# A change to a kernel

A Trainium2 kernel in Tile for eight cores. Each change is traced through the code before it is run; then its result is given, and at the end why.

## The inputs

From the reference program:

~~~python
kernel_name = 'mk_conv_preact_d1_conv_nhwc64_9be2af'
_drawn_inputs = setup_float32
def setup_float32(seed: int = 0):
    np.random.seed(seed)
    _w = jnp.asarray
    def _rec_inputs():
        import jax
        import jax.numpy as jnp
        _gk = jax.random.key(0)
        x = -0.0001246 + 0.9999 * jax.random.normal(jax.random.fold_in(_gk, 1), (8192, 9, 9, 64), jnp.float32)
        return x
    x = _rec_inputs()
    def _L0_conv_setup():
        import jax, jax.numpy as jnp
        import numpy as np
        WS, STRIDE, GRID, HW = (3, 2, 4, 9)
        HEADS, HEAD_DIM, DIM = (4, 16, 64)
        INNER = HEADS * HEAD_DIM
        BATCH = 8192
        _RI = (np.arange(GRID) * STRIDE)[:, None] + np.arange(WS)[None, :]
        _coords = np.array([[x, y] for x in range(WS) for y in range(WS)])
        _REL = _coords[None, :, :] - _coords[:, None, :] + (WS - 1)
        key = jax.random.key(0)
        ks = jax.random.split(key, 6)
        return {'x': jax.random.normal(ks[0], (BATCH, HW, HW, DIM), jnp.float32), 'w_qkv': jax.random.normal(ks[1], (3 * INNER, DIM), jnp.float32) * 0.05, 'pos_embedding': jax.random.normal(ks[2], (2 * WS - 1, 2 * WS - 1), jnp.float32), 'w1': jax.random.normal(ks[3], (DIM // 2, INNER), jnp.float32) * 0.05, 'b1': jnp.zeros((DIM // 2,), jnp.float32), 'ln_g': jnp.ones((DIM // 2,), jnp.float32), 'ln_b': jnp.zeros((DIM // 2,), jnp.float32), 'w2': jax.random.normal(ks[4], (DIM, DIM // 2), jnp.float32) * 0.05, 'b2': jnp.zeros((DIM,), jnp.float32)}
    _L0_conv_all = _L0_conv_setup()
    _L0_conv_in = {k: v for k, v in _L0_conv_all.items() if k in ('w_qkv', 'pos_embedding', 'w1', 'b1', 'ln_g', 'ln_b', 'w2', 'b2', )}
    del _L0_conv_all
    return {
        "x": x,
        "L0_conv_w_qkv": _L0_conv_in["w_qkv"],
        "L0_conv_pos_embedding": _L0_conv_in["pos_embedding"],
        "L0_conv_w1": _L0_conv_in["w1"],
        "L0_conv_b1": _L0_conv_in["b1"],
        "L0_conv_ln_g": _L0_conv_in["ln_g"],
        "L0_conv_ln_b": _L0_conv_in["ln_b"],
        "L0_conv_w2": _L0_conv_in["w2"],
        "L0_conv_b2": _L0_conv_in["b2"],
    }
def setup_float32(seed=0):
    import zlib
    import numpy as np
    out = dict(_drawn_inputs(seed))
    spreads = {'L0_conv_b1': (0.0, 0.1),
     'L0_conv_ln_g': (1.0, 0.2),
     'L0_conv_ln_b': (0.0, 0.442),
     'L0_conv_b2': (0.0, 0.1)}
    factors = {}
    for name, (base, spread) in spreads.items():
        noise = np.random.default_rng([zlib.crc32(name.encode()), seed]).standard_normal(out[name].shape)
        drawn = base * np.exp(spread * noise) if base else spread * noise
        out[name] = jnp.asarray(drawn.astype(out[name].dtype))
    for name, factor in factors.items():
        out[name] = (out[name] * factor).astype(out[name].dtype)
    return out
def setup_inputs():
    return {k: jnp.asarray(v).astype(jnp.bfloat16) for k, v in setup_float32(0).items()}
~~~

## The kernel

This version passes the check below.

~~~python
import numpy as np
import concourse.bass as bass
from concourse import mybir
from concourse.libnrt import PhysicalAddress
from concourse.replica_groups import get_dma_mask_from_physical, logical_to_physical_core_id
BF = mybir.dt.bfloat16
F32 = mybir.dt.float32
ACT = mybir.ActivationFunctionType
ALU = mybir.AluOpType
AX = mybir.AxisListType
NCORE = 8
T = 128
NT = 8
BLK = 32
SAFE_LO = 2.0 ** -40
SAFE_HI = 2.0 ** 60
BIAS_MAX = 40.0
def input_shard_spec():
    return {}
def _consts():
    c = {}
    c["ident"] = np.eye(128, dtype=np.float32)
    p = np.arange(128)
    sec, ch = p // 64, p % 64
    same = (ch[:, None] // 2 == ch[None, :] // 2).astype(np.float32)
    c["gsum0"] = same * (sec[:, None] == 0)
    c["gsum1"] = same
    blk = (p[:, None] // 32 == p[None, :] // 32).astype(np.float32)
    c["mean32"] = blk / 32.0
    c["cent32"] = np.eye(128, dtype=np.float32) - blk / 32.0
    z = np.zeros((108, 8, 32), np.float32)
    for m in range(8):
        for h in range(4):
            z[27 * h:27 * h + 27, m, 8 * h + m] = 1.0
    c["zden"] = z.reshape(108, 256)
    oh = np.zeros((25, 36, 27), np.float32)
    mk = np.zeros((27, 36), np.float32)
    for gx in range(4):
        for r in range(3):
            for s in range(3):
                col = gx * 9 + r * 3 + s
                for rj in range(3):
                    for sj in range(3):
                        j = rj * 9 + 2 * gx + sj
                        oh[(rj - r + 2) * 5 + (sj - s + 2), col, j] = 1.0
                        mk[j, col] = 1.0
    c["oneh"] = oh.reshape(25, 972)
    c["wmask"] = mk
    w = np.zeros((128, 9, 2, 2, 2, 2), np.float32)
    for q in range(128):
        hd = q % 64
        for i in range(9):
            rs = (64 * i + hd) % 9
            r, s = rs // 3, rs % 3
            for dr in range(2):
                for ds in range(2):
                    yp, xp = r - 2 * dr, s - 2 * ds
                    if yp in (0, 1) and xp in (0, 1) and not (dr == 0 and r == 2) and not (ds == 0 and s == 2):
                        w[q, i, dr, ds, yp, xp] = 1.0
    c["w1mask"] = w.reshape(128, 144)
    return c
class K:
    pass
def _setup(tc, nc, ins, k, pool, spool, pp, dpool):
    cn = _consts()
    def const(name):
        a = cn[name]
        d = nc.inline_tensor(a, name="cst_" + name)
        t = pool.tile(list(a.shape), BF, name="c_" + name)
        nc.gpsimd.dma_start(out=t[:], in_=d[:, :])
        return t
    k.ident = const("ident")
    k.gsum0 = const("gsum0")
    k.gsum1 = const("gsum1")
    k.mean32 = const("mean32")
    cent = const("cent32")
    k.zden = const("zden")
    oneh = const("oneh")
    wmask = const("wmask")
    w1mask = const("w1mask")
    wq, w1, w2 = ins["L0_conv_w_qkv"], ins["L0_conv_w1"], ins["L0_conv_w2"]
    wqs = pool.tile([64, 3, 64], BF, name="wqs")
    nc.sync.dma_start(out=wqs[:], in_=wq[:, :].rearrange("(t o) c -> o t c", t=3))
    k.wbd = []
    for t in range(3):
        pt = pp.tile([128, 2, 1024], BF, name="ptw", tag="g")
        nc.tensor.transpose(pt[0:64, 0, 0:64], wqs[:, t, :], k.ident[0:64, 0:64])
        nc.tensor.transpose(pt[64:128, 0, 0:64], wqs[:, t, :], k.ident[0:64, 0:64])
        wb = pool.tile([128, 128], BF, name=f"wbd{t}")
        nc.vector.memset(wb[:], 0.0)
        nc.vector.tensor_copy(out=wb[0:64, 0:64], in_=pt[0:64, 0, 0:64])
        nc.vector.tensor_copy(out=wb[64:128, 64:128], in_=pt[64:128, 0, 0:64])
        k.wbd.append(wb)
    w1s = pool.tile([32, 64], BF, name="w1s")
    nc.sync.dma_start(out=w1s[:], in_=w1[:, :])
    pw = pp.tile([128, 2, 512], F32, name="pw1", tag="g")
    nc.tensor.matmul(pw[0:64, 0, 0:32], lhsT=w1s[:], rhs=cent[0:32, 0:32], start=True, stop=True)
    w1r = pool.tile([64, 9, 32], BF, name="w1r")
    nc.vector.tensor_copy(out=w1r[:], in_=pw[0:64, 0:1, 0:32].to_broadcast([64, 9, 32]))
    dr = dpool.tile([576, 32], BF, name="w1rep")
    nc.sync.dma_start(out=dr[:, :].rearrange("(c r) o -> c r o", r=9), in_=w1r[:])
    gt = pool.tile([128, 9, 32], BF, name="w1gat")
    for hf in range(2):
        nc.sync.dma_start(out=gt[64 * hf:64 * hf + 64], in_=dr[:, :].rearrange("(i p) o -> p i o", p=64))
    k.w4 = pool.tile([128, 9, 16, 32], BF, name="w4")
    for i in range(9):
        nc.vector.tensor_tensor(
            out=k.w4[:, i], in0=gt[:, i:i + 1, :].to_broadcast([128, 16, 32]),
            in1=w1mask[:, 16 * i:16 * i + 16, None].to_broadcast([128, 16, 32]), op=ALU.mult)
    w2s = pool.tile([64, 32], BF, name="w2s")
    nc.sync.dma_start(out=w2s[:], in_=w2[:, :])
    k.w2bd = pool.tile([128, 256], BF, name="w2bd")
    nc.vector.memset(k.w2bd[:], 0.0)
    pt2 = pp.tile([128, 2, 1024], BF, name="ptw2", tag="g")
    for cl in range(4):
        nc.tensor.transpose(pt2[32 * cl:32 * cl + 32, 0, 0:64], w2s[:], k.ident[0:64, 0:64])
    for cl in range(4):
        nc.vector.tensor_copy(out=k.w2bd[32 * cl:32 * cl + 32, 64 * cl:64 * cl + 64], in_=pt2[32 * cl:32 * cl + 32, 0, 0:64])
    vb = pool.tile([128, 3], BF, name="vb")
    for j, nm in enumerate(("L0_conv_b1", "L0_conv_ln_g", "L0_conv_ln_b")):
        for cl in range(4):
            nc.scalar.dma_start(out=vb[32 * cl:32 * cl + 32, j:j + 1], in_=ins[nm][:].unsqueeze(1))
    pb = pp.tile([128, 2, 512], F32, name="pb", tag="g")
    nc.tensor.matmul(pb[:, 0, 0:1], lhsT=cent[:], rhs=vb[:, 0:1], start=True, stop=True)
    k.vec = pool.tile([128, 4], F32, name="vec")
    nc.vector.tensor_copy(out=k.vec[:, 0:1], in_=pb[:, 0, 0:1])
    nc.vector.tensor_copy(out=k.vec[:, 1:3], in_=vb[:, 1:3])
    nc.vector.memset(k.vec[:, 3:4], 1e-5)
    k.b1c, k.lng, k.lnb, k.eps = (k.vec[:, j:j + 1] for j in range(4))
    k.b2 = pool.tile([128, 64], BF, name="b2")
    nc.sync.dma_start(out=k.b2[:], in_=ins["L0_conv_b2"][:].unsqueeze(0).to_broadcast([128, 64]))
    pos = pool.tile([25, 1], BF, name="pos")
    nc.sync.dma_start(out=pos[:], in_=ins["L0_conv_pos_embedding"][:, :].rearrange("a b -> (a b)").unsqueeze(1))
    pe = pp.tile([128, 2, 512], F32, name="pe", tag="g")
    for col in range(36):
        nc.tensor.matmul(pe[0:27, 0, col:col + 1], lhsT=oneh[:, 27 * col:27 * col + 27],
                         rhs=pos[:], start=True, stop=True)
    k.biasv = pool.tile([27, 36], F32, name="biasv")
    nc.vector.tensor_copy(out=k.biasv[:], in_=pe[0:27, 0, 0:36])
    ef = pool.tile([27, 36], F32, name="ef")
    nc.scalar.activation(out=ef[:], in_=k.biasv[:], func=ACT.Exp)
    k.expb = pool.tile([108, 36], BF, name="expb")
    eb = pool.tile([27, 36], BF, name="eb")
    nc.vector.tensor_tensor(out=eb[:], in0=ef[:], in1=wmask[:], op=ALU.mult)
    for h in range(4):
        nc.sync.dma_start(out=k.expb[27 * h:27 * h + 27], in_=eb[:])
    k.safe = pool.tile([128, 144], F32, name="safe")
    nc.gpsimd.memset(k.safe[:], 1.0)
    k.kbd = []
    k.vbd = []
    for j in range(2):
        kb = pool.tile([128, 2, 2, 4, 27, 16], BF, name=f"kbd{j}")
        nc.gpsimd.memset(kb[:].rearrange("p m a b c d -> p (m a b c d)").bitcast(mybir.dt.uint32), 0)
        k.kbd.append(kb)
        vb_ = pool.tile([108, 2, 2, 64, 2, 16], BF, name=f"vbd{j}")
        nc.vector.memset(vb_[:].rearrange("p a b c d e -> p (a b c d e)").bitcast(mybir.dt.uint32), 0)
        k.vbd.append(vb_)
    k.blkno = 0
def _front(nc, k, xsrc):
    st = K()
    st.x = k.px.tile([T, 5184], BF, name="x")
    nc.sync.dma_start(out=st.x[:], in_=xsrc)
    xt = k.pxt.tile([128, 45, T], BF, name="xt")
    xv = st.x[:].rearrange("p (a c) -> p a c", c=64)
    for c0 in range(0, 45, 16):
        n = min(16, 45 - c0)
        pt = k.pg.tile([128, 2, 1024], BF, name="pt", tag="g")
        for j in range(n):
            q = c0 + j
            for s in range(2):
                nc.tensor.transpose(pt[64 * s:64 * s + 64, j // 8, (j % 8) * 128:(j % 8) * 128 + 128], xv[:, q + 36 * s, :], k.ident[:])
        nc.vector.tensor_copy(out=xt[:, c0:c0 + n, :], in_=pt[:].rearrange("p a b -> p (a b)")[:, 0:n * 128].rearrange("p (a b) -> p a b", b=128))
    yield st
    ps = k.pg.tile([128, 2, 512], F32, name="pstat", tag="g")
    for q in range(45):
        nc.tensor.matmul(ps[:, 0, 0:T], lhsT=(k.gsum0 if q < 9 else k.gsum1)[:], rhs=xt[:, q, :], start=(q == 0), stop=(q == 44))
    m = k.psm.tile([128, T], BF, name="m")
    nc.scalar.activation(out=m[:], in_=ps[:, 0, 0:T], func=ACT.Copy, scale=1.0 / 162.0)
    ps2 = k.pg.tile([128, 2, 512], F32, name="pstat2", tag="g")
    for c0 in range(0, 45, 9):
        nc.vector.tensor_tensor(out=xt[:, c0:c0 + 9], in0=xt[:, c0:c0 + 9], in1=m[:, None, :].to_broadcast([128, 9, T]), op=ALU.subtract)
        sq = k.psm.tile([128, 9, T], BF, name="sq")
        nc.gpsimd.tensor_tensor(out=sq[:], in0=xt[:, c0:c0 + 9], in1=xt[:, c0:c0 + 9], op=ALU.mult)
        for j in range(9):
            q = c0 + j
            nc.tensor.matmul(ps2[:, 0, 0:T], lhsT=(k.gsum0 if q < 9 else k.gsum1)[:], rhs=sq[:, j, :], start=(q == 0), stop=(q == 44))
    lv = k.psm.tile([128, T], F32, name="lv")
    nc.scalar.activation(out=lv[:], in_=ps2[:, 0, 0:T], func=ACT.Ln, scale=1.0 / 162.0, bias=k.eps)
    rs = k.psm.tile([128, T], BF, name="rs")
    nc.scalar.activation(out=rs[:], in_=lv[:], func=ACT.Exp, scale=-0.5)
    for c0 in range(0, 45, 15):
        nc.vector.tensor_tensor(out=xt[:, c0:c0 + 15], in0=xt[:, c0:c0 + 15], in1=rs[:, None, :].to_broadcast([128, 15, T]), op=ALU.mult)
    st.xn = xt
    yield st
    st.q = k.pq.tile([128, 45, T], BF, name="q")
    st.k = k.pk.tile([128, 2, 4, 45, 16], BF, name="k")
    for c0 in range(0, 45, 8):
        n = min(8, 45 - c0)
        for which in range(2):
            pt = k.pg.tile([128, 2, 512], F32, name="pqk", tag="g")
            for j in range(0, n, 4):
                w = min(4, n - j)
                nc.tensor.matmul(pt[:, j // 4, 0:w * 128], lhsT=k.wbd[which][:], rhs=xt[:, c0 + j:c0 + j + w, :], start=True, stop=True)
            src = pt[:].rearrange("p a b -> p (a b)")[:, 0:n * 128]
            if which == 0:
                nc.scalar.activation(out=st.q[:, c0:c0 + n, :], in_=src.rearrange("p (a b) -> p a b", b=128), func=ACT.Copy)
            else:
                nc.vector.tensor_copy(out=st.k[:].rearrange("p m b q i -> p q (m b) i")[:, c0:c0 + n], in_=src.rearrange("p (a b i) -> p a b i", b=8, i=16))
    nc.gpsimd.tensor_tensor(out=xv, in0=xv, in1=k.b2[:, None, :].to_broadcast([128, 81, 64]), op=ALU.add)
    st.g = k.pgl.tile([128, T, 25], BF, name="g")
    yield st
def _block_a(nc, k, st, b):
    bk = K()
    kbd, vbd = k.kbd[k.blkno % 2], k.vbd[k.blkno % 2]
    k.blkno += 1
    bk.vbd = vbd
    for h in range(4):
        for s in range(2):
            p0 = 64 * s + 16 * h
            for gyy in range(2):
                nc.sync.dma_start(out=kbd[p0:p0 + 16, :, gyy, h].rearrange("p m j n -> p m (j n)"),
                                  in_=st.k[p0:p0 + 16, :, b, 18 * gyy:18 * gyy + 27].rearrange("p m j n -> p m (j n)"))
    vs = k.pv.tile([90, 64, 2, 16], BF, name="vs")
    xp = st.xn[:].rearrange("p q (m i) -> p (q m) i", m=2)
    for n0 in range(0, 16, 8):
        pt = k.pg.tile([128, 2, 512], F32, name="pv", tag="g")
        for n in range(8):
            nc.tensor.matmul(pt[0:90, n // 4, (n % 4) * 128:(n % 4) * 128 + 128],
                             lhsT=xp[:, :, 16 * b + n0 + n], rhs=k.wbd[2][:], start=True, stop=True)
        nc.vector.tensor_copy(
            out=vs[:].rearrange("p f s n -> p n s f")[:, n0:n0 + 8],
            in_=pt[0:90].rearrange("p a (n s f) -> p (a n) s f", s=2, f=64))
    for gyy in range(2):
        for h in range(4):
            for im in range(2):
                s0 = 36 * gyy + im
                nc.sync.dma_start(
                    out=vbd[27 * h:27 * h + 27, im, gyy, 16 * h:16 * h + 16],
                    in_=vs[s0:s0 + 53:2, 16 * h:16 * h + 16])
    bk.p = k.pp_.tile([108, 16, 2, 144], BF, name="p")
    qv = st.q[:].rearrange("p (y x) i -> p y x i", x=9)
    for n0 in range(0, 16, 3):
        nn = min(3, 16 - n0)
        sp = k.ps.tile([128, 2, 512], F32, name="s", tag="s")
        for n in range(nn):
            for im in range(2):
                for s in range(2):
                    for gyy in range(2):
                        img = 64 * im + 16 * b + n0 + n
                        co = ((n * 2 + im) * 2 + gyy) * 36
                        y0 = 2 * gyy
                        base = qv[64 * s:64 * s + 64, y0:y0 + 3, :, img]
                        ap = [list(z) for z in base.ap]
                        rows, cols = ap[1], ap[2]
                        mvap = bass.AP(tensor=base.tensor, offset=base.offset,
                                       ap=[ap[0], [cols[0] * 2, 4], [rows[0], 3], [cols[0], 3]])
                        nc.tensor.matmul(sp[0:108, s, co:co + 36],
                                         lhsT=kbd[64 * s:64 * s + 64, im, gyy, :, :, n0 + n].rearrange("p h j -> p (h j)"),
                                         rhs=mvap, start=True, stop=True)
        pv = bk.p[:, n0:n0 + nn].rearrange("p n m (s f) -> p s (n m) f", s=2)
        nc.scalar.activation(out=pv, in_=sp[0:108, :, 0:nn * 144].rearrange("p s (a f) -> p s a f", f=72), func=ACT.Exp, scale=0.25)
        fl = bk.p[:, n0:n0 + nn].rearrange("p n m (u f) -> p (n m u) f", f=36)
        nc.vector.tensor_tensor(out=fl, in0=fl, in1=k.expb[:, None, :].to_broadcast([108, nn * 8, 36]), op=ALU.mult)
    pd = k.pg.tile([128, 2, 512], F32, name="pden", tag="g")
    for im in range(2):
        for n in range(16):
            ct = im * 2 + n // 8
            mm = n % 8
            nc.tensor.matmul(pd[32 * ct:32 * ct + 32, 0, 0:144], lhsT=k.zden[:, 32 * mm:32 * mm + 32], rhs=bk.p[:, n, im, :],
                             start=(mm == 0), stop=(mm == 7))
    den = k.psm.tile([128, 144], F32, name="den")
    nc.vector.tensor_copy(out=den[:], in_=pd[:, 0, 0:144])
    lg = k.psm.tile([128, 144], F32, name="lg")
    nc.scalar.activation(out=lg[:], in_=den[:], func=ACT.Ln)
    rec = k.psm.tile([128, 144], BF, name="rec")
    nc.scalar.activation(out=rec[:], in_=lg[:], func=ACT.Exp, scale=-1.0)
    sd = k.pd.tile([4, 4, 8, 144], BF, name="recd")
    nc.sync.dma_start(out=sd[:].rearrange("c h m f -> (c h m) f"), in_=rec[:])
    bk.rb = k.prb.tile([128, 16, 144], BF, name="rb")
    for im in range(2):
        for h in range(4):
            p0 = 64 * im + 16 * h
            nc.sync.dma_start(out=bk.rb[p0:p0 + 16].rearrange("p (a m) f -> p a (m f)", m=8),
                              in_=sd[2 * im:2 * im + 2, h].rearrange("a m f -> a (m f)").unsqueeze(0).to_broadcast([16, 2, 1152]))
    return bk
def _block_b(nc, k, st, bk, b):
    o = k.po.tile([128, 16, 144], BF, name="o")
    for n0 in range(0, 16, 6):
        nn = min(6, 16 - n0)
        pn = k.pg.tile([128, 2, 512], F32, name="pn", tag="g")
        for n in range(nn):
            for im in range(2):
                for gy in range(4):
                    co = (n % 3) * 144 + gy * 36
                    nc.tensor.matmul(pn[64 * im:64 * im + 64, n // 3, co:co + 36],
                                     lhsT=bk.vbd[:, im, gy % 2, :, gy // 2, n0 + n],
                                     rhs=bk.p[:, n0 + n, im, 36 * gy:36 * gy + 36], start=True, stop=True)
        if nn == 6:
            nc.vector.tensor_tensor(out=o[:, n0:n0 + 6].rearrange("p (a n) f -> p a (n f)", a=2), in0=pn[:, :, 0:432],
                                    in1=bk.rb[:, n0:n0 + 6].rearrange("p (a n) f -> p a (n f)", a=2), op=ALU.mult)
        else:
            for a in range((nn + 2) // 3):
                w = min(3, nn - 3 * a)
                nc.vector.tensor_tensor(out=o[:, n0 + 3 * a:n0 + 3 * a + w].rearrange("p n f -> p (n f)"), in0=pn[:, a, 0:144 * w],
                                        in1=bk.rb[:, n0 + 3 * a:n0 + 3 * a + w].rearrange("p n f -> p (n f)"), op=ALU.mult)
    ov = o[:].rearrange("p n (y x i) -> p n y x i", y=4, x=4)
    hp = k.pg.tile([128, 2, 512], F32, name="hp", tag="g")
    first = True
    for i in range(9):
        for dr in range(2):
            for ds in range(2):
                for im in range(2):
                    hv = hp[:, im, 0:400].rearrange("p (n y x) -> p n y x", y=5, x=5)
                    nc.tensor.matmul(hv[:, :, dr:dr + 4, ds:ds + 4],
                                     lhsT=k.w4[64 * im:64 * im + 64, i, 8 * dr + 4 * ds:8 * dr + 4 * ds + 4, :],
                                     rhs=ov[64 * im:64 * im + 64, :, :, :, i],
                                     start=(i == 0 and dr == 0 and ds == 0), stop=(i == 8 and dr == 1 and ds == 1),
                                     skip_group_check=True)
    hs = k.pln.tile([128, 2, 400], BF, name="hs")
    nc.scalar.activation(out=hs[:], in_=hp[:, :, 0:400], func=ACT.Square, bias=k.b1c)
    pv = k.pg.tile([128, 2, 512], F32, name="pvar", tag="g")
    for im in range(2):
        nc.tensor.matmul(pv[:, im, 0:400], lhsT=k.mean32[:], rhs=hs[:, im], start=True, stop=True)
    lv = k.pln.tile([128, 2, 400], F32, name="hlv")
    nc.scalar.activation(out=lv[:], in_=pv[:, :, 0:400], func=ACT.Ln, bias=k.eps)
    rs = k.pln.tile([128, 2, 400], BF, name="hrs")
    nc.scalar.activation(out=rs[:], in_=lv[:], func=ACT.Exp, scale=-0.5)
    gv = st.g[:].rearrange("p (m b n) e -> p m b (n e)", m=2, b=4)[:, :, b]
    nc.vector.scalar_tensor_tensor(out=gv, in0=hp[:, :, 0:400], scalar=k.b1c, in1=rs[:], op0=ALU.add, op1=ALU.mult)
def _tail(nc, k, st):
    gf = st.g[:].rearrange("p a b -> p (a b)")
    nc.scalar.activation(out=gf, in_=gf, func=ACT.Gelu, scale=k.lng, bias=k.lnb)
    xv = st.x[:].rearrange("p (y x c) -> p y x c", x=9, c=64)
    for ey in range(5):
        pt = k.pg.tile([128, 2, 512], F32, name="pw2", tag="g")
        pf = pt[:].rearrange("p a b -> p (a b)")
        for ex in range(4):
            nc.tensor.matmul(pf[:, 256 * ex:256 * ex + 256], lhsT=st.g[:, :, 5 * ey + ex], rhs=k.w2bd[:], start=True, stop=True)
        pe = pf.rearrange("p (x y f) -> p x y f", y=2, f=128)
        for yp in range(2):
            y = 2 * ey + yp
            if y > 8:
                continue
            dst = xv[:, y, 0:8].rearrange("p (a b) c -> p a (b c)", b=2)
            nc.vector.tensor_tensor(out=dst, in0=pe[:, :, yp], in1=dst, op=ALU.add)
    pt = k.pg.tile([128, 2, 512], F32, name="pw2", tag="g")
    for ey in range(5):
        nc.tensor.matmul(pt[:].rearrange("p a b -> p (a b)")[:, 128 * ey:128 * ey + (128 if ey < 4 else 64)].rearrange("p (a b) -> p a b", b=64),
                         lhsT=st.g[:, :, 5 * ey + 4], rhs=k.w2bd[:].rearrange("p (y x c) -> p y x c", y=2, x=2)[:, 0:(2 if ey < 4 else 1), 0, :], start=True, stop=True)
    nd = pt[:].rearrange("p a b -> p (a b)")
    dst = xv[:, 0:8, 8, :]
    nc.vector.tensor_tensor(out=dst, in0=nd[:, 0:512].rearrange("p (a b) -> p a b", b=64), in1=dst, op=ALU.add)
    nc.vector.tensor_tensor(out=xv[:, 8, 8, :], in0=nd[:, 512:576], in1=xv[:, 8, 8, :], op=ALU.add)
def _pools(tc, es, k):
    def sb(name, bufs):
        return es.enter_context(tc.sbuf_pool(name=name, bufs=bufs))
    k.pc = sb("pc", 1)
    k.px = sb("px", 2)
    k.pxt = sb("pxt", 2)
    k.pq = sb("pq", 1)
    k.pk = sb("pk", 1)
    k.pv = sb("pv", 2)
    k.pp_ = sb("pp", 2)
    k.prb = sb("prb", 2)
    k.po = sb("po", 1)
    k.pgl = sb("pgl", 1)
    k.pln = sb("pln", 1)
    k.psm = sb("psm", 2)
    k.ps = es.enter_context(tc.psum_pool(name="ps", bufs=2))
    k.pg = es.enter_context(tc.psum_pool(name="pg", bufs=2))
    k.pd = es.enter_context(tc.tile_pool(name="pd", bufs=4, space=bass.MemoryType.DRAM))
def main_loop(tc, nc, k, xsrc, emit, nt):
    sts = {}
    def front(t):
        for s in _front(nc, k, xsrc(t)):
            sts[t] = s
            yield
    for _ in front(0):
        pass
    for t in range(nt):
        fr = front(t + 1) if t + 1 < nt else iter(())
        st = sts[t]
        prev = None
        for b in range(4):
            bk = _block_a(nc, k, st, b)
            if prev is not None:
                _block_b(nc, k, st, prev, b - 1)
            prev = bk
            if b < 3:
                next(fr, None)
        _block_b(nc, k, st, prev, 3)
        _tail(nc, k, st)
        emit(t, st.x)
CHUNKS = ((0, 2), (2, 4), (4, 6), (6, 7), (7, 8))
def _chip_root(arm):
    rank = arm.logical % NCORE
    phys = logical_to_physical_core_id(arm.logical - rank, arm.node_id_4)
    pa = PhysicalAddress.from_phys(phys, node_id=arm.node_id_4)
    return rank, pa, get_dma_mask_from_physical(arm.pa.phys, phys)
def _mask_of(arm, rank):
    src = logical_to_physical_core_id(arm.logical - arm.logical % NCORE + rank, arm.node_id_4)
    dst = logical_to_physical_core_id(arm.logical - arm.logical % NCORE, arm.node_id_4)
    return get_dma_mask_from_physical(src, dst)
def _exchange(tc, nc, cc, j, obuf, recv, outf, last):
    for arm in tc.SwitchCoreId([mybir.EngineType.Pool]):
        rank, pa, mask = _chip_root(arm)
        if rank:
            if True:
                a, e = CHUNKS[j]
                cc.remote_dma(recv[j][rank - 1], obuf[j][:], remote_sem=cc.sems[j], pid=pa.pnc,
                              routing_id=pa.rid, dma_engine_mask=mask)
        else:
            if j == 0:
                cc.wait_entry_barrier(synchronizes=[recv[0][:]])
            for c in ([j - 1] if j else []) + ([j] if last else []):
                a, e = CHUNKS[c]
                inc = sum(bin(_mask_of(arm, r)).count("1") for r in range(1, NCORE))
                cc.wait_inc(cc.sems[c], inc, acquire=[recv[c][:]])
                for r in range(1, NCORE):
                    nc.gpsimd.dma_start(out=outf[r * NT * T + a * T:r * NT * T + e * T, :], in_=recv[c][r - 1])
def kernel(tc, ins, outs):
    from contextlib import ExitStack
    nc = tc.nc
    pid = nc.sync.partition_id()
    k = K()
    with ExitStack() as es, nc.allow_low_precision(reason="bf16 storage"):
        _pools(tc, es, k)
        x2 = ins["x"][:, :, :, :].rearrange("b h w c -> b (h w c)")
        outf = outs[0][:, :, :, :].rearrange("b h w c -> b (h w c)")
        pdr = es.enter_context(tc.tile_pool(name="pdr", bufs=1, space=bass.MemoryType.DRAM))
        obuf = [pdr.tile([(e - a) * T, 5184], BF, name=f"obuf{j}") for j, (a, e) in enumerate(CHUNKS)]
        recv = [pdr.tile([NCORE - 1, (e - a) * T, 5184], BF, name=f"recv{j}") for j, (a, e) in enumerate(CHUNKS)]
        cc = es.enter_context(tc.collective(replica_groups=[list(range(NCORE))], shared_outs=[r[:] for r in recv], sems=len(CHUNKS)))
        _setup(tc, nc, ins, k, k.pc, None, k.pg, k.pd)
        def xsrc(t):
            return x2[bass.ds(pid * (NT * T) + t * T, T), :]
        def emit(t, xt):
            j = [c for c, (a, e) in enumerate(CHUNKS) if a <= t < e][0]
            a, e = CHUNKS[j]
            nc.sync.dma_start(out=outf[t * T:t * T + T, :], in_=xt[:])
            nc.sync.dma_start(out=obuf[j][(t - a) * T:(t - a) * T + T, :], in_=xt[:])
            if t == e - 1:
                _exchange(tc, nc, cc, j, obuf, recv, outf, e == NT)
        main_loop(tc, nc, k, xsrc, emit, NT)
def bench_kernel(tc, ins, outs):
    from contextlib import ExitStack
    nc = tc.nc
    k = K()
    with ExitStack() as es, nc.allow_low_precision(reason="bf16 storage"):
        _pools(tc, es, k)
        _setup(tc, nc, ins, k, k.pc, None, k.pg, k.pd)
        x2 = ins["x"][:, :, :, :].rearrange("b h w c -> b (h w c)")
        outf = outs[0][:, :, :, :].rearrange("b h w c -> b (h w c)")
        main_loop(tc, nc, k, lambda t: x2[t * T:t * T + T, :], lambda t, xt: nc.sync.dma_start(out=outf[t * T:t * T + T, :], in_=xt[:]), NT)
~~~

## The check

Each version is built for the chip and then run in the instruction-level simulator with its race detector on. The run must end, and the outputs must be finite and agree with the reference within bounds. A version can fail by a data race, a semaphore race, a deadlock, NaN or inf, wrong values, a read of memory that it has not written, or a refusal by the build. The simulator fills memory that was never written with NaN and refuses most reads of bytes that still belong to an earlier tile. Tile gives a tile its slot at its first write; tiles of one tag take their slots in the order in which the code first writes them, while other ready work may be reordered; a deadlock over slots is found when the kernel is built.

## Change 1, to the kernel above

~~~diff
--- before.py
+++ after.py
@@ -28,11 +28,11 @@
     blk = (p[:, None] // 32 == p[None, :] // 32).astype(np.float32)
     c["mean32"] = blk / 32.0
     c["cent32"] = np.eye(128, dtype=np.float32) - blk / 32.0
-    z = np.zeros((108, 8, 32), np.float32)
-    for m in range(8):
+    z = np.zeros((108, 16, 64), np.float32)
+    for m in range(16):
         for h in range(4):
-            z[27 * h:27 * h + 27, m, 8 * h + m] = 1.0
-    c["zden"] = z.reshape(108, 256)
+            z[27 * h:27 * h + 27, m, 16 * h + m] = 1.0
+    c["zden"] = z.reshape(108, 1024)
     oh = np.zeros((25, 36, 27), np.float32)
     mk = np.zeros((27, 36), np.float32)
     for gx in range(4):
@@ -148,19 +148,25 @@
     nc.gpsimd.memset(k.safe[:], 1.0)
     k.kbd = []
     k.vbd = []
+    k.xt = []
     for j in range(2):
-        kb = pool.tile([128, 2, 2, 4, 27, 16], BF, name=f"kbd{j}")
-        nc.gpsimd.memset(kb[:].rearrange("p m a b c d -> p (m a b c d)").bitcast(mybir.dt.uint32), 0)
+        kb = pool.tile([128, 216 * 32 + 640], BF, name=f"kbd{j}")
+        nc.gpsimd.memset(kb[:].bitcast(mybir.dt.uint32), 0)
         k.kbd.append(kb)
-        vb_ = pool.tile([108, 2, 2, 64, 2, 16], BF, name=f"vbd{j}")
-        nc.vector.memset(vb_[:].rearrange("p a b c d e -> p (a b c d e)").bitcast(mybir.dt.uint32), 0)
+        vb_ = pool.tile([108, 2, 2, 4, 2, 64, 4], BF, name=f"vbd{j}")
+        nc.vector.memset(vb_[:].rearrange("p a b c d e f -> p (a b c d e f)").bitcast(mybir.dt.uint32), 0)
         k.vbd.append(vb_)
+        x_ = pool.tile([128, 64, T], BF, name=f"xt{j}")
+        nc.gpsimd.memset(x_[:, 45:64].rearrange("p a b -> p (a b)").bitcast(mybir.dt.uint32), 0)
+        k.xt.append(x_)
+    nc.scalar.preload_act_table_set("natural_log_exp_and_others")
     k.blkno = 0
-def _front(nc, k, xsrc):
+def _front(nc, k, t, xsrc):
     st = K()
     st.x = k.px.tile([T, 5184], BF, name="x")
     nc.sync.dma_start(out=st.x[:], in_=xsrc)
-    xt = k.pxt.tile([128, 45, T], BF, name="xt")
+    xt = k.xt[t % 2]
+    st.xn = xt
     xv = st.x[:].rearrange("p (a c) -> p a c", c=64)
     for c0 in range(0, 45, 16):
         n = min(16, 45 - c0)
@@ -176,77 +182,87 @@
         nc.tensor.matmul(ps[:, 0, 0:T], lhsT=(k.gsum0 if q < 9 else k.gsum1)[:], rhs=xt[:, q, :], start=(q == 0), stop=(q == 44))
     m = k.psm.tile([128, T], BF, name="m")
     nc.scalar.activation(out=m[:], in_=ps[:, 0, 0:T], func=ACT.Copy, scale=1.0 / 162.0)
-    ps2 = k.pg.tile([128, 2, 512], F32, name="pstat2", tag="g")
     for c0 in range(0, 45, 9):
         nc.vector.tensor_tensor(out=xt[:, c0:c0 + 9], in0=xt[:, c0:c0 + 9], in1=m[:, None, :].to_broadcast([128, 9, T]), op=ALU.subtract)
         sq = k.psm.tile([128, 9, T], BF, name="sq")
         nc.gpsimd.tensor_tensor(out=sq[:], in0=xt[:, c0:c0 + 9], in1=xt[:, c0:c0 + 9], op=ALU.mult)
         for j in range(9):
             q = c0 + j
-            nc.tensor.matmul(ps2[:, 0, 0:T], lhsT=(k.gsum0 if q < 9 else k.gsum1)[:], rhs=sq[:, j, :], start=(q == 0), stop=(q == 44))
+            nc.tensor.matmul(ps[:, 1, 0:T], lhsT=(k.gsum0 if q < 9 else k.gsum1)[:], rhs=sq[:, j, :], start=(q == 0), stop=(q == 44))
+    yield st
     lv = k.psm.tile([128, T], F32, name="lv")
-    nc.scalar.activation(out=lv[:], in_=ps2[:, 0, 0:T], func=ACT.Ln, scale=1.0 / 162.0, bias=k.eps)
+    nc.scalar.activation(out=lv[:], in_=ps[:, 1, 0:T], func=ACT.Ln, scale=1.0 / 162.0, bias=k.eps)
     rs = k.psm.tile([128, T], BF, name="rs")
     nc.scalar.activation(out=rs[:], in_=lv[:], func=ACT.Exp, scale=-0.5)
     for c0 in range(0, 45, 15):
         nc.vector.tensor_tensor(out=xt[:, c0:c0 + 15], in0=xt[:, c0:c0 + 15], in1=rs[:, None, :].to_broadcast([128, 15, T]), op=ALU.mult)
-    st.xn = xt
-    yield st
-    st.q = k.pq.tile([128, 45, T], BF, name="q")
-    st.k = k.pk.tile([128, 2, 4, 45, 16], BF, name="k")
-    for c0 in range(0, 45, 8):
-        n = min(8, 45 - c0)
-        for which in range(2):
-            pt = k.pg.tile([128, 2, 512], F32, name="pqk", tag="g")
-            for j in range(0, n, 4):
-                w = min(4, n - j)
-                nc.tensor.matmul(pt[:, j // 4, 0:w * 128], lhsT=k.wbd[which][:], rhs=xt[:, c0 + j:c0 + j + w, :], start=True, stop=True)
-            src = pt[:].rearrange("p a b -> p (a b)")[:, 0:n * 128]
-            if which == 0:
-                nc.scalar.activation(out=st.q[:, c0:c0 + n, :], in_=src.rearrange("p (a b) -> p a b", b=128), func=ACT.Copy)
-            else:
-                nc.vector.tensor_copy(out=st.k[:].rearrange("p m b q i -> p q (m b) i")[:, c0:c0 + n], in_=src.rearrange("p (a b i) -> p a b i", b=8, i=16))
     nc.gpsimd.tensor_tensor(out=xv, in0=xv, in1=k.b2[:, None, :].to_broadcast([128, 81, 64]), op=ALU.add)
     st.g = k.pgl.tile([128, T, 25], BF, name="g")
     yield st
-def _block_a(nc, k, st, b):
+def _qk(nc, k, st, b):
     bk = K()
-    kbd, vbd = k.kbd[k.blkno % 2], k.vbd[k.blkno % 2]
+    bk.q = k.pq.tile([128, 45, 32], BF, name="q")
+    kk = k.pk.tile([128, 45, 32], BF, name="k")
+    bk.kbd = k.kbd[k.blkno % 2]
+    bk.vbd = k.vbd[k.blkno % 2]
     k.blkno += 1
-    bk.vbd = vbd
+    xb = st.xn[:, 0:45].rearrange("p q (m b n) -> p q m b n", m=2, b=4)[:, :, :, b]
+    def mm(pt, bank, which, c0):
+        nc.tensor.matmul(pt[:, bank, 0:480].rearrange("p (q m n) -> p q m n", m=2, n=16), lhsT=k.wbd[which][:],
+                         rhs=xb[:, c0:c0 + 15], start=True, stop=True)
+    pq = k.pg.tile([128, 2, 512], F32, name="pq", tag="g")
+    mm(pq, 0, 0, 0)
+    mm(pq, 1, 0, 15)
+    nc.scalar.activation(out=bk.q[:, 0:30].rearrange("p (a q) i -> p a (q i)", a=2), in_=pq[:, :, 0:480], func=ACT.Copy)
+    pk = k.pg.tile([128, 2, 512], F32, name="pk", tag="g")
+    mm(pk, 0, 1, 0)
+    mm(pk, 1, 1, 15)
+    nc.vector.tensor_copy(out=kk[:, 0:30].rearrange("p (a q) i -> p a (q i)", a=2), in_=pk[:, :, 0:480])
+    pr = k.pg.tile([128, 2, 512], F32, name="pr", tag="g")
+    mm(pr, 0, 1, 30)
+    mm(pr, 1, 0, 30)
+    nc.vector.tensor_copy(out=kk[:, 30:45].rearrange("p q i -> p (q i)"), in_=pr[:, 0, 0:480])
+    nc.scalar.activation(out=bk.q[:, 30:45].rearrange("p q i -> p (q i)"), in_=pr[:, 1, 0:480], func=ACT.Copy)
+    kd = bk.kbd[:, 0:216 * 32].rearrange("p (g h f) -> p g h f", g=2, h=4)
+    kf = kk[:].rearrange("p q i -> p (q i)")
     for h in range(4):
         for s in range(2):
             p0 = 64 * s + 16 * h
-            for gyy in range(2):
-                nc.sync.dma_start(out=kbd[p0:p0 + 16, :, gyy, h].rearrange("p m j n -> p m (j n)"),
-                                  in_=st.k[p0:p0 + 16, :, b, 18 * gyy:18 * gyy + 27].rearrange("p m j n -> p m (j n)"))
-    vs = k.pv.tile([90, 64, 2, 16], BF, name="vs")
+            src = kf[p0:p0 + 16, 0:864]
+            src = bass.AP(tensor=src.tensor, offset=src.offset, ap=[list(src.ap[0]), [576, 2], [1, 864]])
+            nc.sync.dma_start(out=kd[p0:p0 + 16, :, h], in_=src)
+    return bk
+def _v(nc, k, st, bk, b):
+    vs = k.pv.tile([90, 4, 2, 64, 4], BF, name="vs")
     xp = st.xn[:].rearrange("p q (m i) -> p (q m) i", m=2)
     for n0 in range(0, 16, 8):
         pt = k.pg.tile([128, 2, 512], F32, name="pv", tag="g")
         for n in range(8):
-            nc.tensor.matmul(pt[0:90, n // 4, (n % 4) * 128:(n % 4) * 128 + 128],
+            nc.tensor.matmul(pt[:, n // 4].rearrange("p (s c f) -> p s c f", s=2, c=4)[:, :, n % 4],
                              lhsT=xp[:, :, 16 * b + n0 + n], rhs=k.wbd[2][:], start=True, stop=True)
+        a0 = n0 // 4
         nc.vector.tensor_copy(
-            out=vs[:].rearrange("p f s n -> p n s f")[:, n0:n0 + 8],
-            in_=pt[0:90].rearrange("p a (n s f) -> p (a n) s f", s=2, f=64))
+            out=vs[:, a0:a0 + 2].rearrange("p a s f c -> p (a s) c f"),
+            in_=pt[0:90].rearrange("p a (s c f) -> p (a s) c f", s=2, c=4))
     for gyy in range(2):
         for h in range(4):
             for im in range(2):
                 s0 = 36 * gyy + im
                 nc.sync.dma_start(
-                    out=vbd[27 * h:27 * h + 27, im, gyy, 16 * h:16 * h + 16],
-                    in_=vs[s0:s0 + 53:2, 16 * h:16 * h + 16])
+                    out=bk.vbd[27 * h:27 * h + 27, im, gyy].rearrange("p a s f c -> p (a s) (f c)")[:, :, 64 * h:64 * h + 64],
+                    in_=vs[s0:s0 + 53:2].rearrange("p a s f c -> p (a s) (f c)")[:, :, 64 * h:64 * h + 64])
+def _scores(nc, k, bk, b):
+    kbd = bk.kbd
     bk.p = k.pp_.tile([108, 16, 2, 144], BF, name="p")
-    qv = st.q[:].rearrange("p (y x) i -> p y x i", x=9)
+    qv = bk.q[:].rearrange("p (y x) i -> p y x i", x=9)
     for n0 in range(0, 16, 3):
         nn = min(3, 16 - n0)
         sp = k.ps.tile([128, 2, 512], F32, name="s", tag="s")
         for n in range(nn):
             for im in range(2):
-                for s in range(2):
-                    for gyy in range(2):
-                        img = 64 * im + 16 * b + n0 + n
+                for gyy in range(2):
+                    for s in range(2):
+                        img = 16 * im + n0 + n
                         co = ((n * 2 + im) * 2 + gyy) * 36
                         y0 = 2 * gyy
                         base = qv[64 * s:64 * s + 64, y0:y0 + 3, :, img]
@@ -254,46 +270,37 @@
                         rows, cols = ap[1], ap[2]
                         mvap = bass.AP(tensor=base.tensor, offset=base.offset,
                                        ap=[ap[0], [cols[0] * 2, 4], [rows[0], 3], [cols[0], 3]])
-                        nc.tensor.matmul(sp[0:108, s, co:co + 36],
-                                         lhsT=kbd[64 * s:64 * s + 64, im, gyy, :, :, n0 + n].rearrange("p h j -> p (h j)"),
+                        k0 = gyy * 108 * 32 + img
+                        nc.tensor.matmul(sp[:, s, co:co + 36], lhsT=kbd[64 * s:64 * s + 64, k0:k0 + 127 * 32 + 1:32],
                                          rhs=mvap, start=True, stop=True)
         pv = bk.p[:, n0:n0 + nn].rearrange("p n m (s f) -> p s (n m) f", s=2)
         nc.scalar.activation(out=pv, in_=sp[0:108, :, 0:nn * 144].rearrange("p s (a f) -> p s a f", f=72), func=ACT.Exp, scale=0.25)
         fl = bk.p[:, n0:n0 + nn].rearrange("p n m (u f) -> p (n m u) f", f=36)
         nc.vector.tensor_tensor(out=fl, in0=fl, in1=k.expb[:, None, :].to_broadcast([108, nn * 8, 36]), op=ALU.mult)
     pd = k.pg.tile([128, 2, 512], F32, name="pden", tag="g")
-    for im in range(2):
-        for n in range(16):
-            ct = im * 2 + n // 8
-            mm = n % 8
-            nc.tensor.matmul(pd[32 * ct:32 * ct + 32, 0, 0:144], lhsT=k.zden[:, 32 * mm:32 * mm + 32], rhs=bk.p[:, n, im, :],
-                             start=(mm == 0), stop=(mm == 7))
+    for n in range(16):
+        for im in range(2):
+            nc.tensor.matmul(pd[64 * im:64 * im + 64, 0, 0:144], lhsT=k.zden[:, 64 * n:64 * n + 64], rhs=bk.p[:, n, im, :],
+                             start=(n == 0), stop=(n == 15))
     den = k.psm.tile([128, 144], F32, name="den")
-    nc.vector.tensor_copy(out=den[:], in_=pd[:, 0, 0:144])
-    lg = k.psm.tile([128, 144], F32, name="lg")
-    nc.scalar.activation(out=lg[:], in_=den[:], func=ACT.Ln)
+    nc.scalar.activation(out=den[:], in_=pd[:, 0, 0:144], func=ACT.Ln)
     rec = k.psm.tile([128, 144], BF, name="rec")
-    nc.scalar.activation(out=rec[:], in_=lg[:], func=ACT.Exp, scale=-1.0)
-    sd = k.pd.tile([4, 4, 8, 144], BF, name="recd")
-    nc.sync.dma_start(out=sd[:].rearrange("c h m f -> (c h m) f"), in_=rec[:])
+    nc.scalar.activation(out=rec[:], in_=den[:], func=ACT.Exp, scale=-1.0)
+    sd = k.pd.tile([8, 16 * 144], BF, name="recd")
+    nc.sync.dma_start(out=sd[:].rearrange("c (n f) -> (c n) f", f=144), in_=rec[:])
     bk.rb = k.prb.tile([128, 16, 144], BF, name="rb")
-    for im in range(2):
-        for h in range(4):
-            p0 = 64 * im + 16 * h
-            nc.sync.dma_start(out=bk.rb[p0:p0 + 16].rearrange("p (a m) f -> p a (m f)", m=8),
-                              in_=sd[2 * im:2 * im + 2, h].rearrange("a m f -> a (m f)").unsqueeze(0).to_broadcast([16, 2, 1152]))
-    return bk
-def _block_b(nc, k, st, bk, b):
+    nc.sync.dma_start(out=bk.rb[:].rearrange("p n f -> p (n f)"), in_=sd[:].unsqueeze(1).to_broadcast([8, 16, 2304]))
+def _mix(nc, k, st, bk, b):
     o = k.po.tile([128, 16, 144], BF, name="o")
     for n0 in range(0, 16, 6):
         nn = min(6, 16 - n0)
         pn = k.pg.tile([128, 2, 512], F32, name="pn", tag="g")
         for n in range(nn):
-            for im in range(2):
-                for gy in range(4):
+            for gy in range(4):
+                for im in range(2):
                     co = (n % 3) * 144 + gy * 36
                     nc.tensor.matmul(pn[64 * im:64 * im + 64, n // 3, co:co + 36],
-                                     lhsT=bk.vbd[:, im, gy % 2, :, gy // 2, n0 + n],
+                                     lhsT=bk.vbd[:, im, gy % 2, (n0 + n) // 4, gy // 2, :, (n0 + n) % 4],
                                      rhs=bk.p[:, n0 + n, im, 36 * gy:36 * gy + 36], start=True, stop=True)
         if nn == 6:
             nc.vector.tensor_tensor(out=o[:, n0:n0 + 6].rearrange("p (a n) f -> p a (n f)", a=2), in0=pn[:, :, 0:432],
@@ -305,7 +312,6 @@
                                         in1=bk.rb[:, n0 + 3 * a:n0 + 3 * a + w].rearrange("p n f -> p (n f)"), op=ALU.mult)
     ov = o[:].rearrange("p n (y x i) -> p n y x i", y=4, x=4)
     hp = k.pg.tile([128, 2, 512], F32, name="hp", tag="g")
-    first = True
     for i in range(9):
         for dr in range(2):
             for ds in range(2):
@@ -318,18 +324,21 @@
                                      skip_group_check=True)
     hs = k.pln.tile([128, 2, 400], BF, name="hs")
     nc.scalar.activation(out=hs[:], in_=hp[:, :, 0:400], func=ACT.Square, bias=k.b1c)
+    hc = k.pln.tile([128, 2, 400], BF, name="hc")
+    nc.vector.tensor_scalar(out=hc[:], in0=hp[:, :, 0:400], scalar1=k.b1c, scalar2=None, op0=ALU.add)
     pv = k.pg.tile([128, 2, 512], F32, name="pvar", tag="g")
     for im in range(2):
         nc.tensor.matmul(pv[:, im, 0:400], lhsT=k.mean32[:], rhs=hs[:, im], start=True, stop=True)
-    lv = k.pln.tile([128, 2, 400], F32, name="hlv")
-    nc.scalar.activation(out=lv[:], in_=pv[:, :, 0:400], func=ACT.Ln, bias=k.eps)
+    nc.scalar.activation(out=pv[:, :, 0:400], in_=pv[:, :, 0:400], func=ACT.Ln, bias=k.eps)
     rs = k.pln.tile([128, 2, 400], BF, name="hrs")
-    nc.scalar.activation(out=rs[:], in_=lv[:], func=ACT.Exp, scale=-0.5)
+    nc.scalar.activation(out=rs[:], in_=pv[:, :, 0:400], func=ACT.Exp, scale=-0.5)
     gv = st.g[:].rearrange("p (m b n) e -> p m b (n e)", m=2, b=4)[:, :, b]
-    nc.vector.scalar_tensor_tensor(out=gv, in0=hp[:, :, 0:400], scalar=k.b1c, in1=rs[:], op0=ALU.add, op1=ALU.mult)
-def _tail(nc, k, st):
+    nc.gpsimd.tensor_tensor(out=gv, in0=hc[:], in1=rs[:], op=ALU.mult)
+def _tail(tc, nc, k, st):
     gf = st.g[:].rearrange("p a b -> p (a b)")
-    nc.scalar.activation(out=gf, in_=gf, func=ACT.Gelu, scale=k.lng, bias=k.lnb)
+    ge = nc.scalar.activation(out=gf, in_=gf, func=ACT.Gelu, scale=k.lng, bias=k.lnb)
+    with tc.issue_after(ge.ins if hasattr(ge, "ins") else ge):
+        nc.scalar.preload_act_table_set("natural_log_exp_and_others")
     xv = st.x[:].rearrange("p (y x c) -> p y x c", x=9, c=64)
     for ey in range(5):
         pt = k.pg.tile([128, 2, 512], F32, name="pw2", tag="g")
@@ -356,10 +365,10 @@
         return es.enter_context(tc.sbuf_pool(name=name, bufs=bufs))
     k.pc = sb("pc", 1)
     k.px = sb("px", 2)
-    k.pxt = sb("pxt", 2)
-    k.pq = sb("pq", 1)
-    k.pk = sb("pk", 1)
-    k.pv = sb("pv", 2)
+    k.pxt = None
+    k.pq = sb("pq", 2)
+    k.pk = sb("pk", 2)
+    k.pv = sb("pv", 1)
     k.pp_ = sb("pp", 2)
     k.prb = sb("prb", 2)
     k.po = sb("po", 1)
@@ -372,25 +381,31 @@
 def main_loop(tc, nc, k, xsrc, emit, nt):
     sts = {}
     def front(t):
-        for s in _front(nc, k, xsrc(t)):
+        for s in _front(nc, k, t, xsrc(t)):
             sts[t] = s
             yield
     for _ in front(0):
         pass
-    for t in range(nt):
-        fr = front(t + 1) if t + 1 < nt else iter(())
-        st = sts[t]
-        prev = None
-        for b in range(4):
-            bk = _block_a(nc, k, st, b)
-            if prev is not None:
-                _block_b(nc, k, st, prev, b - 1)
-            prev = bk
+    nb = 4 * nt
+    bks = {0: _qk(nc, k, sts[0], 0)}
+    fr = iter(())
+    for B in range(nb + 1):
+        t, b = divmod(B, 4)
+        if B < nb:
+            if b == 0 and t + 1 < nt:
+                fr = front(t + 1)
             if b < 3:
                 next(fr, None)
-        _block_b(nc, k, st, prev, 3)
-        _tail(nc, k, st)
-        emit(t, st.x)
+            _v(nc, k, sts[t], bks[B], b)
+            if B + 1 < nb:
+                bks[B + 1] = _qk(nc, k, sts[(B + 1) // 4], (B + 1) % 4)
+            _scores(nc, k, bks[B], b)
+        if B:
+            tp, bp = divmod(B - 1, 4)
+            _mix(nc, k, sts[tp], bks[B - 1], bp)
+            if bp == 3:
+                _tail(tc, nc, k, sts[tp])
+                emit(tp, sts[tp].x)
 CHUNKS = ((0, 2), (2, 4), (4, 6), (6, 7), (7, 8))
 def _chip_root(arm):
     rank = arm.logical % NCORE
~~~

### Trace

1. The hunks in order.
   - `zden` becomes [108, 1024], sixteen 64-column one-hot groups.
   - `_setup`: `kbd` is flat [128, 7552], `vbd` is regrouped, two persistent `xt` tiles [128, 64, 128] are added, and an activation table preload.
   - `_front`: takes `t` and uses `k.xt[t % 2]`; both statistics share one `ps` tile (banks 0 and 1); a yield moves; Q/K leave.
   - `_block_a` splits into `_qk`, `_v` and `_scores`; the denominators go through `sd` [8, 2304] and one `rb` DMA.
   - `_mix`: new `vbd` index, `hc` added, Ln in place in PSUM, last product on GpSimd.
   - `_tail`: preload after Gelu.
   - Pools: `pxt` gone, `pq`/`pk` 2, `pv` 1. `px` stays 2, `pg` stays 2.
   - `main_loop`: one block stream B = 0..32, with `_mix` and `_tail` one iteration late.

2. `zden`. Column 16h+n of group n puts the sum of head h on partition 64im+16h+n. `sd` row c is (im, h), and `rb` broadcasts row c to partitions 16c..16c+15, that is 64im+16h+d. This is the layout of `o` and `pn`. The output AP is [128, 2304] and the input [8, 16, 2304]: equal element counts and the same order. Whether the DMA builder wants equal ranks the Trainium skill does not say; no fault is taken from it.

3. `kbd`. `kd` covers 216*32 = 6912 columns, with f = 27*32 = 864. The source starts 576 = 18*32 apart for the two `gyy`; the second run ends at 576+864 = 1440 = 45*32, inside the tile. The largest `lhsT` read is k0 = 3456+31, last column 3487+4064 = 7551 of 7552. The padding was zeroed by the memset, and only rows 0..107 of `sp` are used. Off-diagonal heads remain zero because each DMA writes only its own 16 partitions in its own h block. Closed.

4. `_v`. `xp` has 64*2 = 128 columns; rows 45..63 of `xt` are zeroed in setup and never rewritten. PSUM column s*256+c*64+f is copied as (a s) c f into `vs` in the order a, s, f, c; the two sides agree. `vbd` takes 64 contiguous (f c) entries per head, 16 features by 4 images. `_mix` indexes `(n0 + n) // 4`, `gy // 2`, all f, `(n0 + n) % 4`, which matches.

5. `_qk`. `xb[:, c0:c0+15]` has 15*32 = 480 fp32 columns, 1920 bytes, inside one bank. Images are m*16+n, matched by `img = 16 * im + n0 + n`. All 45 positions of q and k are written: 0..29 and 30..44.

6. `_mix` operands. `hc` reads PSUM on VectorE; the GpSimd multiply reads `hc` and `hrs`, both SBUF, and writes `st.g` in SBUF, so no PSUM operand reaches GpSimd. The in-place Ln writes fp32 to PSUM, which the Trainium skill's PSUM page allows ScalarE (4-byte writes). Legal.

7. Space, in bytes per partition. Small constants through `safe` are about 19200, `kbd` 30208, `vbd` 32768, `xt` 32768, together 114944. Then `px` 20736, `pq`+`pk` 11520, `pv` 4096, `pp` 18432, `prb` 9216, `po` 4608, `pgl` 6400, `pln` 4800, `psm` 8384. The total is 203136 against about 212992 (208 KiB usable, per the Trainium skill's SBUF page). It fits with roughly 9.6 KiB over.

8. PSUM tag "g" has two slots. Does `ps`, held across the second yield, starve `_mix`? One slot is left. `pq`, `pk`, `pr`, `pv`, `pden` and `pn` are each used singly. `hp` is released after `hs` and `hc`, neither of which needs `pvar`; in the earlier code the last product read `hp` too, and `hc` now removes that. One slot suffices.

9. The main loop, first trips. `front(0)` runs to its end: x(0) in one `px` slot. B=0: t=0, b=0, `fr = front(1)`; `next` loads x(1) into the second slot. B=1 and B=2 run the statistics and the rest of front(1), three yields in all. At B=3, `_qk` for block 4 reads `sts[1]`, complete by then.

10. B=4, t=1, b=0. The lines come in this order: `fr = front(t + 1)`, `next(fr, None)`, `_v`, `_qk`, `_scores`, and only then `_mix(nc, k, sts[tp], bks[B - 1], bp)` with tp=0, bp=3, `_tail` and `emit(0, ...)`. The `next` makes x(2): `st.x = k.px.tile(...)` and its load. With `k.px = sb("px", 2)`, x(2) needs the slot of x(0). Is x(0) finished? No: `_tail` for tile 0 still adds into `xv`, and `emit` sends `xt[:]` to `outf` and `obuf`, all later in this same iteration. So the load of x(2) must wait for emit(0).

11. Can emit(0) be reordered in front of it? Other ready work may move ahead, so the load alone would simply wait. But the same first stage of front(2) also has `pt = k.pg.tile([128, 2, 1024], BF, name="pt", tag="g")`, first written by transposes of `xv`, that is of x(2). Tiles of tag "g" are first written in code order. `_mix` for block 3 opens `pn`, `hp` and `pvar`, and `_tail(0)` opens `pw2`, all with tag "g" and all later in the code than that `pt`.

12. The chain closes: x(2) waits for the release of x(0); that waits for emit(0) and `_tail(0)`; `_tail(0)` needs `st.g` from `_mix` of block 3, and `pw2`; those "g" tiles come behind `pt` of front(2); `pt` waits for x(2). No second "g" slot helps, because the obstacle is the order of first writes, not the count. In the earlier loop `_tail` and `emit` of t-1 were traced before `front(t + 1)` started, so x(t-1) was released by earlier code and the cycle did not exist.

13. Remaining places. `k.xt[0]` is rewritten by front(2) at B=4; its last readers, `_qk` at B=2 and `_v` at B=3, precede it in code. `st.g` with one slot: g(1) is first written by `_mix` at B=5, after `_tail(0)` at B=4. The collective code is unchanged, and `emit` keeps its order of t. `preload_act_table_set` has no printed definition; nothing is concluded from it.

14. Weighing. Layouts, bounds, operand legality and space close. The cycle over the `px` slot and the order of tag "g" at B=4 does not depend on data or timing, and it should be met when slots are assigned at build, before any value is computed. The forecast is a deadlock.

Verdict before the run: it deadlocks (chance of passing: 8 in 100).

### Result

The version deadlocked.

~~~text
concourse.bass_interp.DeadlockException: Deadlock detected!
Tile x_2418 (needed by I-2419, InstDMACopy from kernel.py::167) is waiting for a slot of tag 'x' (without tag= or offset=, a tile's tag is its name) of pool 'px' (bufs=2); all of that tag's slots are held by x_313, x_551.
If the tiles on a line above must be live at the same time, raise bufs= for their tag or give some of them another tag.
Core 0, ins I-2421, InstMatmult from kernel.py::177 deadlocked waiting for instruction I-2419, InstDMACopy from kernel.py::167 to complete in instruction I-2421
Core 0, ins I-2422, InstMatmult from kernel.py::177 deadlocked waiting for instruction I-2419, InstDMACopy from kernel.py::167 to complete in instruction I-2422
Core 0, ins I-2422, InstMatmult from kernel.py::177 deadlocked waiting for instruction I-2421, InstMatmult from kernel.py::177 to start in instruction I-2422
Core 0, ins I-2423, InstMatmult from kernel.py::177 deadlocked waiting for instruction I-2421, InstMatmult from kernel.py::177 to start in instruction I-2423
Core 0, ins I-2424, InstMatmult from kernel.py::177 deadlocked waiting for instruction I-2422, InstMatmult from /opt
~~~

## Trying a fix

Steps 10 to 12 found it: `x_2418`, loaded by I-2419, finds both `px` slots held by `x_313` and `x_551`, and I-2421 waits for that load. A repair is to trace `emit` of the old tile first; shifting the three stages by one block keeps `px` at 2.

~~~diff
--- before.py
+++ after.py
@@ -395,5 +395,5 @@
             if b == 0 and t + 1 < nt:
                 fr = front(t + 1)
-            if b < 3:
+            if b > 0:
                 next(fr, None)
             _v(nc, k, sts[t], bks[B], b)
~~~

The first stage of `front(2)` now comes at B=5, after `_tail` and `emit` of tile 0 at B=4, so its slot is released by earlier code. The third stage comes at B=7, just before `_qk` of block 8. `ps` is held from b=2 to b=3, leaving one "g" slot, enough since `hc` frees `hp` before `pvar`. No space is added. The remaining risk is a fault in the new layouts or in the table preload that the deadlock hid. Chance of passing: 85 in 100.

The patched version passed the check.

The patched version passed, though it was not run on a chip. The patch cures the fault: the load of x(2) now follows `emit` of tile 0 in the code. It gives up a block of lead, since each front stage starts one block later and the third ends in the iteration whose `_qk` reads it. Tracing `_mix`, `_tail` and `emit` ahead of `fr = front(t + 1)` is another place to mend.

## Why change 1 failed

The deciding rule is Tile's: a slot goes out at a tile's first write, and tiles of one tag are first written in code order. A load that waits for a slot is harmless by itself. It closes a cycle once a tile written from it stands, in another tag, ahead of the tiles that the releasing work needs. Before the change, `_tail` and `emit` of a tile were traced before the front that reuses its slot. The printed messages show the wait for the `px` slot and the matmuls behind the load, and break off before any line about tag "g". That link rests on the code and on the pass of the patched version.

On a chip. The build stops while the instructions are being ordered, so no program exists and nothing reaches a chip.

The trace in hindsight. The forecast of a deadlock was right, and steps 10 to 12, which decided it, hold. The patched version keeps the rest of the change, so its pass settles the doubts left open in steps 2 and 13: the build accepts the `rb` broadcast DMA of unequal ranks, and `preload_act_table_set` causes no failure in the check. It also bears out step 8 on a "g" slot held by `ps` across a yield: one slot is left, and it suffices.

To carry over. When a loop is re-pipelined so that a tile's last use moves an iteration later, list for each pool the live tiles at the point of the next first write, and check that the releasing work waits for nothing that is ordered behind that write, including through other tags both share. Releasing work that comes earlier in the code than the write is the simple way to meet this; later releasing work is safe too where no such chain leads back to the write.
